# A change to a kernel

A Trainium2 kernel in Tile for eight cores. Each change is traced through the code before it is run; then its result is given, and at the end why.

## The inputs

From the reference program:

~~~python
kernel_name = 'mk_seq_postln_d1_jaxref_r8_73e5c8'
~~~

The reference program's inputs, by name, type and shape, before any split over the cores:

~~~text
L0_attn_x: bfloat16 [2, 1024, 256]
L0_attn_w_dkv: bfloat16 [256, 64]
L0_attn_w_kr: bfloat16 [256, 64]
L0_attn_w_uk: bfloat16 [64, 2048]
L0_attn_w_uv: bfloat16 [64, 2048]
L0_attn_w_dq: bfloat16 [256, 192]
L0_attn_w_qr: bfloat16 [192, 1024]
L0_attn_w_uq: bfloat16 [192, 2048]
L0_attn_w_o: bfloat16 [2048, 256]
L0_ffn_w1: bfloat16 [682, 256]
L0_ffn_w3: bfloat16 [682, 256]
L0_ffn_w2: bfloat16 [256, 682]
~~~

## The kernel

This version passes the check below.

~~~python
import numpy as np
import ml_dtypes
from contextlib import ExitStack
import concourse.bass as bass
import concourse.tile as tile
from concourse import mybir
BF = mybir.dt.bfloat16
HF = mybir.dt.float16
F32 = mybir.dt.float32
ACT = mybir.ActivationFunctionType
ALU = mybir.AluOpType
AX = mybir.AxisListType
S = 1024
D = 256
TOK = 256
HID = 682
HS = 86
SHIFT = 70.0
SCALE = float(1.0 / np.sqrt(np.float32(192.0)))
EPS = 1e-5
R_LO = float(np.exp(-80.0))
R_HI = float(np.exp(70.0))
BIAS = -SHIFT
ALL8 = ("core_a", "core_b", "hbm")
def input_shard_spec():
    return {
        "L0_attn_x": ("core_a", None, None),
        "L0_attn_w_uq": (None, ALL8),
        "L0_attn_w_uk": (None, ALL8),
        "L0_attn_w_uv": (None, ALL8),
        "L0_attn_w_o": (ALL8, None),
        "L0_ffn_w2": (ALL8, None),
    }
def _tables():
    inv = 1.0 / 10000.0 ** (np.arange(0, 64, 2, dtype=np.float32) / 64.0)
    ang = np.arange(S, dtype=np.float32)[:, None] * inv[None, :].astype(np.float32)
    cc = np.repeat(np.cos(ang).T, 2, axis=0)
    ss = np.repeat(np.sin(ang).T, 2, axis=0)
    ss[0::2] *= -1.0
    full = np.stack([np.concatenate([cc, cc]), np.concatenate([ss, ss])], axis=1)
    keys = np.concatenate([full[0:64, 0], full[0:64, 1]], axis=0)
    return np.ascontiguousarray(full).astype(np.float16), np.ascontiguousarray(keys).astype(np.float16)
def kernel(tc: tile.TileContext, ins: dict, outs: list) -> None:
    nc = tc.nc
    x = ins["L0_attn_x"]
    g = lambda n: ins["L0_attn_" + n]
    f = lambda n: ins["L0_ffn_" + n]
    out = outs[0]
    groups = [list(range(8))]
    full_np, keys_np = _tables()
    table = nc.inline_tensor(full_np, name="rope_tab")
    ktable = nc.inline_tensor(keys_np, name="rope_keys")
    eye_h = nc.inline_tensor(np.eye(128, dtype=np.float16), name="eye_h")
    eye_b = nc.inline_tensor(np.eye(128, dtype=ml_dtypes.bfloat16), name="eye_b")
    mk = np.ones((8, 128), np.float32)
    mk[7, 0:6] = 0.0
    mask_t = nc.inline_tensor(mk, name="mask_t")
    with ExitStack() as es:
        cp = es.enter_context(tc.sbuf_pool(name="const", bufs=1))
        wp = es.enter_context(tc.sbuf_pool(name="work", bufs=2))
        qp = es.enter_context(tc.sbuf_pool(name="qp", bufs=4))
        ppool = es.enter_context(tc.sbuf_pool(name="pt", bufs=5))
        psS = es.enter_context(tc.psum_pool(name="psS", bufs=2))
        psB = es.enter_context(tc.psum_pool(name="psB", bufs=1))
        xb = [cp.tile([128, 4, 256], BF, name=f"xb{i}") for i in range(2)]
        eyeb = cp.tile([128, 128], BF, name="eyeb")
        eyeh = cp.tile([128, 128], HF, name="eyeh")
        wuqs = cp.tile([96, 2, 256], BF, name="wuqs")
        wuks = cp.tile([64, 256], BF, name="wuks")
        wk = cp.tile([128, 2, 128], BF, name="wk")
        wdq = cp.tile([128, 2, 192], BF, name="wdq")
        kt = cp.tile([128, S], HF, name="kt")
        qt = cp.tile([128, 2, TOK], HF, name="qt")
        cols = ((0, 256), (256, 640), (640, 1024))
        wqr = [cp.tile([96, 2, hi - lo], BF, name=f"wqr{lo}") for lo, hi in cols]
        wqrs = [cp.tile([96, 2, hi - lo], BF, name=f"wqrs{lo}") for lo, hi in cols]
        wuvs = cp.tile([64, 256], BF, name="wuvs")
        wos = cp.tile([128, 2, 256], BF, name="wos")
        w13 = cp.tile([HS, 2, 256], BF, name="w13")
        w2s = cp.tile([32, 688], BF, name="w2s")
        xo = cp.tile([128, 2, 256], BF, name="xo")
        mask = cp.tile([128, 1], F32, name="mask")
        nc.sync.dma_start(out=xb[0][:], in_=x[0, 0:512].rearrange("(t p) d -> p t d", p=128))
        nc.scalar.dma_start(out=eyeb[:], in_=eye_b[:, :])
        nc.sync.dma_start(out=xb[1][:], in_=x[0, 512:1024].rearrange("(t p) d -> p t d", p=128))
        nc.scalar.dma_start(out=wuqs[:], in_=g("w_uq").rearrange("(r p) n -> p r n", p=96))
        nc.scalar.dma_start(out=wuks[:], in_=g("w_uk")[:, :])
        nc.sync.dma_start(out=wk[:, :, 0:64], in_=g("w_kr").rearrange("(c p) n -> p c n", p=128))
        nc.scalar.dma_start(out=wdq[:], in_=g("w_dq").rearrange("(c p) n -> p c n", p=128))
        nc.sync.dma_start(out=wk[:, :, 64:128], in_=g("w_dkv").rearrange("(c p) n -> p c n", p=128))
        nc.sync.dma_start(out=wqr[0][:], in_=g("w_qr")[:, 0:256].rearrange("(r p) n -> p r n", p=96))
        nc.sync.dma_start(out=kt[:, 0:512], in_=ktable[:, 0:512])
        nc.sync.dma_start(out=kt[:, 512:1024], in_=ktable[:, 512:1024])
        pid = nc.sync.partition_id()
        off = (pid % 4) * TOK
        nc.sync.dma_start(out=qt[:], in_=table[:, :, bass.ds(off, TOK)])
        hoff = nc.s_assert_within(pid * HS - (pid // 7) * 6, 0, HID - HS,
                                  skip_runtime_bounds_check_because="pid <= 7, and pid // 7 takes the last slice back to HID - HS")
        nc.sync.dma_start(out=wqr[1][:], in_=g("w_qr")[:, 256:640].rearrange("(r p) n -> p r n", p=96))
        nc.gpsimd.memset(w2s[:, 602:608], 0.0)
        for i, n in enumerate(("w1", "w3")):
            nc.sync.dma_start(out=w13[:, i, :], in_=f(n)[bass.ds(hoff, HS), :])
        nc.sync.dma_start(out=wqr[2][:], in_=g("w_qr")[:, 640:1024].rearrange("(r p) n -> p r n", p=96))
        nc.sync.dma_start(out=w2s[:, 0:602], in_=f("w2")[:, 0:602])
        nc.sync.dma_start(out=w2s[:, 608:688], in_=f("w2")[:, 602:682])
        nc.sync.dma_start(out=mask[:], in_=mask_t[bass.ds(pid, 1), :].rearrange("a p -> p a"))
        nc.sync.dma_start(out=wuvs[:], in_=g("w_uv")[:, :])
        nc.sync.dma_start(out=wos[:], in_=g("w_o").rearrange("(h p) n -> p h n", p=128))
        nc.sync.dma_start(out=eyeh[:], in_=eye_h[:, :])
        nc.sync.dma_start(out=xo[:], in_=x[0, bass.ds(off, TOK), :].rearrange("(t p) d -> p t d", p=128))
        mhalf = cp.tile([128, 1], F32, name="mhalf")
        nc.gpsimd.memset(mhalf[:], -0.5)
        ones = cp.tile([128, 128], F32, name="ones")
        nc.gpsimd.memset(ones[:], 1.0)
        z = cp.tile([128, 512], BF, name="z")
        nc.vector.memset(z[:], 0.0)
        warm = cp.tile([128, 1], F32, name="warm")
        nc.scalar.activation(warm[:], mhalf[:], ACT.Exp)
        es.enter_context(tc.manual_schedule(engines={mybir.EngineType.PE, mybir.EngineType.Activation, mybir.EngineType.DVE, mybir.EngineType.Pool}))
        def s_tile(dt=F32):
            return psS.tile([128, 2, 512], dt, name="ps_s")
        def bank(tag, shape, dt=F32):
            return psB.tile(shape, dt, name="ps_" + tag)
        def keep_warm(n, tag):
            zp = bank(tag, [128, 512])
            for _ in range(n):
                nc.tensor.matmul(zp[:], z[:, 0:128], z[:], start=True, stop=True)
        keep_warm(8, "C")
        pid_pe = nc.tensor.partition_id()
        off_pe = (pid_pe % 4) * TOK
        def swap(dst, src, eng):
            d = dst.rearrange("p (i two) -> p i two", two=2)
            v = src.rearrange("p (i two) -> p i two", two=2)
            for b in range(2):
                eng.tensor_copy(d[:, :, b], v[:, :, 1 - b])
        wks = cp.tile([128, 2, 128], BF, name="wks")
        for c in range(2):
            nc.gpsimd.tensor_copy(wks[:, c, 0:64], wk[:, c, 0:64])
            swap(wks[:, c, 64:128], wk[:, c, 0:64], nc.gpsimd)
        def swap_qr(i):
            for r in range(2):
                swap(wqrs[i][:, r], wqr[i][:, r], nc.gpsimd)
        swap_qr(0)
        wqk_all = cp.tile([96, 8, 256], HF, name="wqk_all")
        wvo_all = cp.tile([128, 8, 256], HF, name="wvo_all")
        wqk_own = cp.tile([96, 256], HF, name="wqk_own")
        tT = cp.tile([128, 512], BF, name="tT")
        xT = cp.tile([128, 2, S], BF, name="xT")
        def x_t(n):
            for c in range(2):
                p = s_tile(BF)[:, 0, :] if n == 0 else bank("AO"[c], [128, 512], BF)[:]
                for t in range(4):
                    nc.tensor.transpose(p[:, t * 128:(t + 1) * 128], xb[n][:, t, c * 128:(c + 1) * 128], eyeb[:])
                (nc.scalar.copy if c else nc.vector.tensor_copy)(xT[:, c, n * 512:(n + 1) * 512], p)
        x_t(0)
        p = bank("L", [128, 512], BF)
        for h in range(2):
            for r in range(2):
                nc.tensor.transpose(p[:, h * 192 + r * 96:h * 192 + r * 96 + 96], wuqs[:, r, h * 128:(h + 1) * 128], eyeb[0:96, 0:96])
        for h in range(2):
            nc.tensor.transpose(p[:, 384 + h * 64:448 + h * 64], wuks[:, h * 128:(h + 1) * 128], eyeb[0:64, 0:64])
        nc.vector.tensor_copy(tT[:], p[:])
        x_t(1)
        p = bank("L", [96, 2, 128])
        for h in range(2):
            for r in range(2):
                nc.tensor.matmul(p[:, r, h * 64:h * 64 + 64], tT[:, h * 192 + r * 96:h * 192 + r * 96 + 96],
                                 tT[:, 384 + h * 64:448 + h * 64], start=True, stop=True)
        nc.vector.tensor_copy(wqk_own[:], p[:].rearrange("p r n -> p (r n)"))
        with tc.collective(replica_groups=groups, shared_outs=[wqk_all[:]], sems=1) as cc:
            inc = cc.remote_dma_broadcast_einops(wqk_all[:], wqk_own[:], remote_sem=cc.sems[0], repeat="R p f -> S p R f")
            cc.wait_inc(cc.sems[0], inc, acquire=[wqk_all[:]])
        swap_qr(1)
        swap_qr(2)
        kn = cp.tile([128, S], HF, name="kn")
        pk = [s_tile()[:, 0, :] for _ in range(2)]
        for n in range(2):
            for c in range(2):
                nc.tensor.matmul(pk[n], wks[:, c, :], xT[:, c, n * 512:(n + 1) * 512], start=c == 0, stop=c == 1)
        ta = wp.tile([128, S], HF, name="kta")
        def rope_k(n):
            c = slice(n * 512, (n + 1) * 512)
            nc.vector.tensor_tensor(out=ta[:, c], in0=pk[n], in1=kt[:, c], op=ALU.mult)
            nc.vector.tensor_tensor(out=kn[0:64, c], in0=ta[0:64, c], in1=ta[64:128, c], op=ALU.add)
        rope_k(0)
        rope_k(1)
        cq = cp.tile([96, 2, TOK], HF, name="cq")
        pc = bank("A", [96, 2, 256])
        for m in range(2):
            for c in range(2):
                nc.tensor.matmul(pc[:, m, :], wdq[:, c, m * 96:m * 96 + 96], xT[:, c, bass.ds(off_pe, TOK)], start=c == 0, stop=c == 1)
        nc.scalar.copy(cq[:], pc[:])
        pl = [bank(t, [128, 512])[:] for t in "OC"]
        for n in range(2):
            for c in range(2):
                nc.tensor.matmul(pl[n], wk[:, c, :], xT[:, c, n * 512:(n + 1) * 512], start=c == 0, stop=c == 1)
            nc.scalar.copy(kn[64:128, n * 512:(n + 1) * 512], pl[n][64:128])
        v1 = cp.tile([128, 8, 65], HF, name="v1")
        nc.gpsimd.memset(v1[:, :, 64:65], 1.0)
        def values():
            pv = bank("C", [128, 8, 64])
            for t in range(8):
                for c in range(2):
                    nc.tensor.matmul(pv[:, t, :], xT[:, c, t * 128:(t + 1) * 128], wk[:, c, 64:128], start=c == 0, stop=c == 1)
            nc.scalar.copy(v1[:, :, 0:64], pv[:])
        qh = [cp.tile([128, 2, 2, 128], HF, name=f"qh{j}") for j in range(8)]
        def rope_q(j, tag="A"):
            part_j = 0 if j < 2 else 1 if j < 5 else 2
            lo = j * 128 - cols[part_j][0]
            ab = bank(tag, [128, 2, 256])
            for k, w in enumerate((wqr[part_j], wqrs[part_j])):
                for r in range(2):
                    nc.tensor.matmul(ab[:, k, :], w[:, r, lo:lo + 128], cq[:, r, :], start=r == 0, stop=r == 1)
            if j == 3:
                src = qp.tile([128, 2, 256], HF, name="qab")
                nc.scalar.copy(src[:], ab[:])
            else:
                src = ab
            tq = qp.tile([128, 2, 256], HF, name="qta")
            nc.vector.tensor_tensor(out=tq[:], in0=src[:], in1=qt[:], op=ALU.mult)
            for i in range(2):
                t = tq[i * 64:i * 64 + 64].rearrange("p k (b q) -> p k b q", b=2)
                (nc.vector if j < 2 else nc.gpsimd).tensor_tensor(out=qh[j][0:64, :, i, :], in0=t[:, 0], in1=t[:, 1], op=ALU.add)
        partners = {}
        def rope_mm(j, copy):
            part_j = 1 if j < 5 else 2
            lo = j * 128 - cols[part_j][0]
            a = bank("A", [128, 256])
            for r in range(2):
                nc.tensor.matmul(a[:], wqr[part_j][:, r, lo:lo + 128], cq[:, r, :], start=r == 0, stop=r == 1)
            ab = qp.tile([128, 2, 256], HF, name="qab")
            copy(ab[:, 0], a[:])
            for i in range(2):
                nc.sync.dma_start(out=ab[i::2, 1], in_=ab[1 - i::2, 0])
            partners[j] = ab
        def rope_fin(j):
            tq = qp.tile([128, 2, 256], HF, name="qta")
            nc.vector.tensor_tensor(out=tq[:], in0=partners[j][:], in1=qt[:], op=ALU.mult)
            for i in range(2):
                t = tq[i * 64:i * 64 + 64].rearrange("p k (b q) -> p k b q", b=2)
                (nc.vector if j in (4, 5, 6) else nc.gpsimd).tensor_tensor(out=qh[j][0:64, :, i, :], in0=t[:, 0], in1=t[:, 1], op=ALU.add)
        def lat_q(j, tag="L"):
            pq = bank(tag, [128, 2, 128])
            for r in range(2):
                nc.tensor.matmul(pq[:], wqk_all[:, j, r * 128:(r + 1) * 128], cq[:, r, :], start=r == 0, stop=r == 1)
            copy = nc.scalar.copy if j < 1 else nc.vector.tensor_copy
            for i in range(2):
                copy(qh[j][64:128, :, i, :], pq[i * 64:i * 64 + 64])
        olat = [cp.tile([128, 8, 2, 64], HF, name=f"olat{b}") for b in range(2)]
        rsum = cp.tile([128, 2, 8, 2], F32, name="rsum")
        pts, pos, accs, oTs = {}, {}, {}, {}
        def chunk(i):
            return i // 16, (i // 2) % 8, i % 2
        def scores(i):
            b, j, kh = chunk(i)
            ps = psS.tile([128, 4, 256], F32, name="ps_s")
            for kb in range(4):
                kk = (kh * 4 + kb) * 128
                nc.tensor.matmul(ps[:, kb, :], kn[:, kk:kk + 128], qh[j][:, b].rearrange("p i q -> p (i q)"), start=True, stop=True)
            pt = ppool.tile([128, 4, 2, 128], BF, name="ptile")
            nc.scalar.activation(pt[:].rearrange("p k i q -> p k (i q)"), ps[:], ACT.Exp, bias=BIAS, scale=SCALE)
            pts[i] = pt
        def pv(i):
            b, j, kh = chunk(i)
            if kh == 0:
                pos[0] = bank("A" if i == 30 else "O", [128, 2, 65])
            po = pos[0]
            pt = pts.pop(i)
            for u in range(2):
                for kb in range(4):
                    nc.tensor.matmul(po[:, u, :], pt[:, kb, u, :], v1[:, kh * 4 + kb, :], start=kh == 0 and kb == 0 and u == 0, stop=kh == 1 and kb == 3 and u == 1)
            if kh == 1:
                normalize(po, b, j)
        def normalize(po, b, j):
            l = rsum[:, b, j, :]
            nc.vector.reciprocal(l, po[:, :, 64])
            nc.vector.tensor_tensor(out=olat[b][:, j], in0=po[:, :, 0:64], in1=l.unsqueeze(2).to_broadcast([128, 2, 64]), op=ALU.mult)
        def o_t(b, js, tag):
            p = bank(tag, [128, len(js), 128], HF)
            for u, j in enumerate(js):
                nc.tensor.transpose(p[:, u, :], olat[b][:, j].rearrange("p h l -> p (h l)"), eyeh[:])
            oT = wp.tile([128, len(js), 128], HF, name=f"oT{len(js)}")
            nc.vector.tensor_copy(oT[:], p[:])
            for u, j in enumerate(js):
                oTs[b, j] = oT[:, u, :]
        def proj(b, js):
            if js[0] == 0:
                accs[b] = bank("C", [128, 256])
                nc.tensor.matmul(accs[b][:], eyeb[:], xo[:, b, :], start=True, stop=False)
            for j in js:
                nc.tensor.matmul(accs[b][:], oTs.pop((b, j)), wvo_all[:, j, :], start=False, stop=j == 7)
        sc = cp.tile([128, 8], F32, name="sc")
        neg = cp.tile([128, 3], F32, name="neg")
        part = cp.tile([128, 3], F32, name="part")
        part_all = cp.tile([128, 8, 3], F32, name="part_all")
        up_own = cp.tile([128, 344], BF, name="up_own")
        up_all = cp.tile([128, 8, 344], BF, name="up_all")
        dn_own = cp.tile([128, 192], BF, name="dn_own")
        dn_all = cp.tile([128, 8, 192], BF, name="dn_all")
        nc.gpsimd.memset(dn_own[:, 160:192], 0.0)
        w13T = cp.tile([128, 4, 768], BF, name="w13T")
        nc.gpsimd.memset(w13T[:, :, 688:768], 0.0)
        wuvT = cp.tile([128, 128], BF, name="wuvT")
        wvo_own = cp.tile([128, 256], HF, name="wvo_own")
        q13 = cp.tile([HS, 2, 256], BF, name="q13")
        q2 = cp.tile([32, 688], BF, name="q2")
        def gather(dst, src):
            with tc.collective(replica_groups=groups, shared_outs=[dst[:]], sems=1) as cc:
                inc = cc.remote_dma_broadcast_einops(dst[:], src[:], remote_sem=cc.sems[0], repeat="R p f -> S p R f")
                cc.wait_inc(cc.sems[0], inc, acquire=[dst[:]])
        nc.gpsimd.memset(part[:], 0.0)
        def abs_sum(i):
            src, n = ((w13[:, 0, :], HS), (w13[:, 1, :], HS), (w2s[:], 32))[i]
            with nc.allow_low_precision(reason="fp32 sums"):
                nc.vector.tensor_reduce(part[0:n, i:i + 1], src, axis=AX.X, op=ALU.add, apply_absolute_value=True)
            if i == 2:
                nc.gpsimd.tensor_scalar(out=part[:, 0:2], in0=part[:, 0:2], scalar1=mask[:, 0:1], scalar2=None, op0=ALU.mult)
                gather(part_all, part)
        def wvo_a():
            p = bank("C", [128, 128], BF)
            for h in range(2):
                nc.tensor.transpose(p[:, h * 64:h * 64 + 64], wuvs[:, h * 128:(h + 1) * 128], eyeb[0:64, 0:64])
            nc.vector.tensor_copy(wuvT[:], p[:])
        def wvo_b():
            p = bank("C", [128, 256])
            for h in range(2):
                nc.tensor.matmul(p[h * 64:h * 64 + 64, :], wuvT[:, h * 64:h * 64 + 64], wos[:, h, :], start=True, stop=True)
            nc.vector.tensor_copy(wvo_own[:], p[:])
            gather(wvo_all, wvo_own)
        tot = cp.tile([128, 3], F32, name="tot")
        def totals():
            nc.vector.tensor_reduce(tot[:], part_all[:].rearrange("p r k -> p k r"), axis=AX.X, op=ALU.add)
        def scales():
            p3 = bank("C", [128, 3])
            nc.tensor.matmul(p3[:], ones[:], tot[:], start=True, stop=True)
            nc.vector.tensor_scalar(out=sc[:, 0:3], in0=p3[:], scalar1=1.0 / (HID * D), scalar2=None, op0=ALU.mult)
            nc.vector.tensor_scalar(out=sc[:, 3:6], in0=sc[:, 0:3], scalar1=0.5, scalar2=None, op0=ALU.mult)
            nc.vector.tensor_scalar(out=neg[:], in0=sc[:, 0:3], scalar1=-0.5, scalar2=None, op0=ALU.mult)
            nc.vector.tensor_tensor(out=sc[:, 6:7], in0=sc[:, 0:1], in1=sc[:, 1:2], op=ALU.mult)
            nc.vector.tensor_tensor(out=sc[:, 6:7], in0=sc[:, 6:7], in1=sc[:, 5:6], op=ALU.mult)
        los = [cp.tile([128, n], BF, name=f"lo{i}") for i, n in enumerate((256, 256, 688))]
        his = [cp.tile([128, n], BF, name=f"hi{i}") for i, n in enumerate((256, 256, 688))]
        q_ops = ((w13[:, 0, :], q13[:, 0, :], HS), (w13[:, 1, :], q13[:, 1, :], HS), (w2s[:], q2[:], 32))
        def quant(i, step):
            src, dst, n = q_ops[i]
            lo, hi = los[i][0:n], his[i][0:n]
            if step == 0:
                nc.vector.tensor_scalar(out=lo, in0=src, scalar1=neg[0:n, i:i + 1], scalar2=None, op0=ALU.is_lt)
            elif step == 1:
                nc.vector.tensor_scalar(out=hi, in0=src, scalar1=sc[0:n, 3 + i:4 + i], scalar2=None, op0=ALU.is_gt)
            else:
                nc.vector.tensor_tensor(out=dst, in0=hi, in1=lo, op=ALU.subtract)
        def ffn_a():
            p = bank("L", [128, 4, HS], BF)
            for i in range(2):
                for c in range(2):
                    nc.tensor.transpose(p[:, c * 2 + i, :], q13[:, i, c * 128:(c + 1) * 128], eyeb[0:HS, 0:HS])
            nc.vector.tensor_copy(up_own[:], p[:].rearrange("p a b -> p (a b)"))
            gather(up_all, up_own)
            for a in range(4):
                nc.gpsimd.tensor_copy(w13T[:, a, 0:688].rearrange("p (r h) -> p r h", r=8), up_all[:, :, a * HS:(a + 1) * HS])
        def ffn_b():
            p = bank("L", [128, 6, 32], BF)
            for k in range(6):
                m = min(128, 688 - k * 128)
                nc.tensor.transpose(p[0:m, k, :], q2[:, k * 128:k * 128 + m], eyeb[0:32, 0:32])
            nc.vector.tensor_copy(dn_own[:, 0:160], p[:, 0:5, :].rearrange("p a b -> p (a b)"))
            nc.vector.tensor_copy(dn_own[0:48, 160:192], p[0:48, 5, :])
            gather(dn_all, dn_own)
        epsb = cp.tile([128, 1], F32, name="epsb")
        nc.gpsimd.memset(epsb[:], EPS)
        def act_table(func):
            junk = wp.tile([128, 1], F32, name="junk")
            nc.scalar.activation(junk[:], ones[:, 0:1], func)
        def ln_stats(src, on_act=False):
            st = wp.tile([128, 6], F32, name="st")
            mv = wp.tile([128, 2], F32, name="mv")
            nc.vector.bn_stats(st[:], src)
            nc.vector.bn_aggr(mv[:], st[:])
            rs = wp.tile([128, 1], F32, name="rs")
            if on_act:
                sd = wp.tile([128, 1], F32, name="sd")
                nc.scalar.activation(sd[:], mv[:, 1:2], ACT.Sqrt, bias=epsb[:])
                nc.vector.reciprocal(rs[:], sd[:])
                return mv, rs
            ve = wp.tile([128, 1], F32, name="ve")
            nc.vector.tensor_scalar(out=ve[:], in0=mv[:, 1:2], scalar1=EPS, scalar2=None, op0=ALU.add)
            nc.gpsimd.tensor_tensor(out=rs[:], in0=ve[:], in1=mhalf[:, 0:1], op=ALU.pow)
            return mv, rs
        def ln_apply(dst, src, mv, rs):
            nc.vector.tensor_scalar(out=dst, in0=src, scalar1=mv[:, 0:1], scalar2=rs[:], op0=ALU.subtract, op1=ALU.mult)
        every = [cp.tile([128, 8, 256], BF, name=f"every{b}") for b in range(2)]
        y = [cp.tile([128, 256], BF, name=f"y{b}") for b in range(2)]
        flag = cp.tile([128, 1], F32, name="flag")
        flag_all = cp.tile([128, 8, 1], F32, name="flag_all")
        st8 = {}
        def t_stats(b, on_act=False):
            st8[b, "ln"] = ln_stats(accs[b][:], on_act)
        def t_apply(b):
            x1h = wp.tile([128, 256], HF, name="x1h")
            ln_apply(x1h[:], accs[b][:], *st8[b, "ln"])
            st8[b, "x1h"] = x1h
        def t_tr(b):
            x1T = wp.tile([128, 2, 128], HF, name="x1T")
            p = bank("L", [128, 2, 128], HF)
            for c in range(2):
                nc.tensor.transpose(p[:, c, :], st8[b, "x1h"][:, c * 128:(c + 1) * 128], eyeh[:])
            nc.vector.tensor_copy(x1T[:], p[:])
            st8[b, "x1T"] = x1T
            st8[b, "gT"] = wp.tile([128, 6, 128], BF, name="gT")
        def t_up(b, n, wide, tag="A"):
            x1T = st8[b, "x1T"]
            p = s_tile()[:, :, 0:256] if wide else bank(tag, [128, 2, 256])[:]
            for kk in range(2):
                k = n * 2 + kk
                for i in range(2):
                    for c in range(2):
                        nc.tensor.matmul(p[:, i, kk * 128:(kk + 1) * 128], w13T[:, c * 2 + i, k * 128:(k + 1) * 128], x1T[:, c, :], start=c == 0, stop=c == 1)
            th = qp.tile([128, 256], F32, name="th")
            st8[b, n] = p, th
            nc.scalar.activation(th[:], p[:, 0, :], ACT.Tanh, scale=sc[:, 3:4])
        def t_gate(b, n):
            (p, th), gT = st8[b, n], st8[b, "gT"]
            nc.vector.scalar_tensor_tensor(out=th[:], in0=th[:], scalar=1.0, in1=p[:, 0, :], op0=ALU.add, op1=ALU.mult)
            nc.vector.scalar_tensor_tensor(out=gT[:, 2 * n:2 * n + 2, :].rearrange("p k t -> p (k t)"), in0=th[:], scalar=sc[:, 6:7], in1=p[:, 1, :], op0=ALU.mult, op1=ALU.mult)
        def t_down(b, on_act=False, order=range(6)):
            gT = st8[b, "gT"]
            p = bank("L", [128, 256])
            nc.tensor.matmul(p[:], eyeh[:], st8[b, "x1h"][:], start=True, stop=False)
            for k in order:
                nc.tensor.matmul(p[:], gT[:, k, :], dn_all[:, :, k * 32:(k + 1) * 32], start=False, stop=k == order[-1])
            st8[b, "p2"], st8[b, "ln2"] = p, ln_stats(p[:], on_act)
        def t_out(b):
            ln_apply(y[b][:], st8[b, "p2"][:], *st8[b, "ln2"])
        def flags():
            ok = wp.tile([128, 16, 2], F32, name="ok")
            l = rsum[:].rearrange("p b j i -> p (b j i)")
            o = ok[:].rearrange("p a b -> p (a b)")
            nc.vector.tensor_scalar(out=o, in0=l, scalar1=R_LO, scalar2=None, op0=ALU.is_ge)
            nc.vector.scalar_tensor_tensor(out=o, in0=l, scalar=R_HI, in1=o, op0=ALU.is_le, op1=ALU.mult)
            with nc.allow_low_precision(reason="0 or 1"):
                nc.vector.tensor_reduce(flag[:], o, axis=AX.X, op=ALU.min)
        def send(b, parts=1):
            rows = out[:, :, :].flatten_outer_dims().rearrange("(r b p) n -> b p r n", r=8, b=2)[b]
            n = 128 // parts
            cuts = [slice(i * n, (i + 1) * n) for i in range(parts)]
            with tc.collective(replica_groups=groups, shared_outs=[every[b][:]], sems=parts) as cc:
                incs = [cc.remote_dma_broadcast_einops(every[b][c], y[b][c], remote_sem=m, repeat="R p f -> S p R f") for c, m in zip(cuts, cc.sems)]
                for c, m, inc in zip(cuts, cc.sems, incs):
                    cc.wait_inc(m, inc, acquire=[every[b][c]])
            for c in cuts:
                nc.sync.dma_start(out=rows[c], in_=every[b][c])
        rope_q(0)
        lat_q(0)
        rope_q(1, "O")
        values()
        scores(0)
        lat_q(1)
        abs_sum(0)
        scores(1)
        rope_q(2)
        abs_sum(1)
        fill = {
            0: [(lat_q, 2), (rope_q, 3)], 1: [(lat_q, 3), (rope_mm, 4, nc.scalar.copy)], 2: [(rope_mm, 5, nc.vector.tensor_copy), (abs_sum, 2), (wvo_a,)],
            3: [(lat_q, 4), (rope_fin, 4)], 4: [(rope_mm, 6, nc.scalar.copy), (wvo_b,)], 5: [(lat_q, 5), (rope_fin, 5)],
            6: [(rope_mm, 7, nc.vector.tensor_copy), (totals,)], 7: [(lat_q, 6), (rope_fin, 6)], 8: [(scales,)], 9: [(rope_fin, 7), (lat_q, 7), (quant, 0, 0)],
            10: [(o_t, 0, (0, 1), "A"), (quant, 0, 1), (quant, 0, 2)], 11: [(proj, 0, (0, 1)), (quant, 1, 0), (quant, 1, 1)],
            12: [(o_t, 0, (2, 3), "A"), (quant, 1, 2)], 13: [(proj, 0, (2, 3)), (ffn_a,), (quant, 2, 0)], 14: [(o_t, 0, (4, 5), "A"), (quant, 2, 1)],
            15: [(proj, 0, (4, 5)), (quant, 2, 2)], 16: [(ffn_b,)],
            17: [(o_t, 0, (6, 7), "A")], 18: [(proj, 0, (6, 7)), (t_stats, 0)], 19: [(t_apply, 0)], 20: [(o_t, 1, (0, 1), "A")],
            22: [(t_tr, 0), (proj, 1, (0, 1))], 23: [(t_up, 0, 0, False, "A")],
            24: [(t_up, 0, 1, False, "L"), (t_gate, 0, 0)], 25: [(t_up, 0, 2, False, "A"), (t_gate, 0, 1)], 26: [(o_t, 1, (2, 3), "L"), (t_gate, 0, 2)],
            27: [(t_down, 0), (proj, 1, (2, 3))], 28: [(o_t, 1, (4, 5), "A")], 29: [(proj, 1, (4, 5)), (t_out, 0), (send, 0)],
        }
        for i in range(32):
            if i + 2 < 32:
                scores(i + 2)
            late = i != 31 and (i % 2 or i == 30)
            if late:
                pv(i)
            for fn, *a in fill.get(i, ()):
                fn(*a)
            if not late:
                pv(i)
        act_table(ACT.Sqrt)
        o_t(1, (6, 7), "L")
        proj(1, (6, 7))
        keep_warm(7, "O")
        t_stats(1, True)
        act_table(ACT.Tanh)
        t_apply(1)
        t_tr(1)
        flags()
        gather(flag_all, flag)
        x1T, gT = st8[1, "x1T"], st8[1, "gT"]
        hs, ths, h3s = [], [], {}
        for n in range(3):
            hs.append([s_tile()[:, 0, 0:256] if n < 2 else bank("A", [128, 256])[:], bank("OCL"[n], [128, 256])[:]])
        for n, i in ((0, 0), (1, 0), (0, 1), (2, 0), (2, 1), (1, 1)):
            h = hs[n][i]
            for kk in range(2):
                k = n * 2 + kk
                for c in range(2):
                    nc.tensor.matmul(h[:, kk * 128:(kk + 1) * 128], w13T[:, c * 2 + i, k * 128:(k + 1) * 128], x1T[:, c, :], start=c == 0, stop=c == 1)
        for n in range(3):
            h = hs[n]
            th = qp.tile([128, 256], BF, name="thb")
            nc.scalar.activation(th[:], h[0], ACT.Tanh, scale=sc[:, 3:4])
            ths.append(th)
        def gate_a(n):
            nc.vector.scalar_tensor_tensor(out=ths[n][:], in0=ths[n][:], scalar=1.0, in1=hs[n][0], op0=ALU.add, op1=ALU.mult)
        def gate_b(n):
            o = gT[:, 2 * n:2 * n + 2, :].rearrange("p k t -> p (k t)")
            if n in h3s:
                nc.vector.tensor_tensor(out=o, in0=ths[n][:], in1=h3s[n][:], op=ALU.mult)
            else:
                nc.vector.scalar_tensor_tensor(out=o, in0=ths[n][:], scalar=sc[:, 6:7], in1=hs[n][1], op0=ALU.mult, op1=ALU.mult)
        gate_a(0)
        gate_a(1)
        for n in (2, 1):
            h3s[n] = qp.tile([128, 256], BF, name="h3s")
            nc.scalar.activation(h3s[n][:], hs[n][1], ACT.Copy, scale=sc[:, 6:7])
        act_table(ACT.Sqrt)
        gate_b(0)
        gate_a(2)
        gate_b(2)
        gate_b(1)
        good = wp.tile([128, 1], F32, name="good")
        nc.vector.tensor_reduce(good[:], flag_all[:, :, 0], axis=AX.X, op=ALU.min)
        t_down(1, True, (0, 1, 4, 5, 2, 3))
        pg = bank("C", [1, 1])
        nc.tensor.matmul(pg[:], good[:], ones[:, 0:1], start=True, stop=True)
        t_out(1)
        ngood = cp.tile([1, 1], mybir.dt.int32, name="ngood")
        nc.vector.tensor_copy(ngood[:], pg[:])
        send(1, 2)
        count = nc.values_load(ngood[0:1, 0:1], min_val=0, max_val=128)
        with tc.If(count < 128):
            for b in range(2):
                for j in range(8):
                    po = bank("O", [128, 2, 65])
                    for i in range(2):
                        ps = s_tile()
                        for n in range(2):
                            nc.tensor.matmul(ps[:, n, :], qh[j][:, b, i, :], kn[:, n * 512:(n + 1) * 512], start=True, stop=True)
                        mx = wp.tile([128, 1], F32, name="mx")
                        nc.vector.tensor_reduce(mx[:], ps[:].rearrange("p n k -> p (n k)"), axis=AX.X, op=ALU.max)
                        nm = wp.tile([128, 1], F32, name="nm")
                        nc.vector.tensor_scalar(out=nm[:], in0=mx[:], scalar1=-SCALE, scalar2=None, op0=ALU.mult)
                        pe = wp.tile([128, 8, 128], BF, name="pe")
                        nc.scalar.activation(pe[:].rearrange("p k q -> p (k q)"), ps[:].rearrange("p n k -> p (n k)"), ACT.Exp, bias=nm[:], scale=SCALE)
                        pp = bank("A", [128, 8, 128], BF)
                        for kb in range(8):
                            nc.tensor.transpose(pp[:, kb, :], pe[:, kb, :], eyeb[:])
                        pt = wp.tile([128, 8, 128], BF, name="pt2")
                        nc.vector.tensor_copy(pt[:], pp[:])
                        for kb in range(8):
                            nc.tensor.matmul(po[:, i, :], pt[:, kb, :], v1[:, kb, :], start=kb == 0, stop=kb == 7)
                    normalize(po, b, j)
                for m in range(4):
                    o_t(b, (2 * m, 2 * m + 1), "L")
                    proj(b, (2 * m, 2 * m + 1))
                t_stats(b)
                t_apply(b)
                t_tr(b)
                for n in range(3):
                    t_up(b, n, False)
                    t_gate(b, n)
                t_down(b)
                t_out(b)
                send(b)
~~~

## The check

Each version is built for the chip and then run in the instruction-level simulator with its race detector on. The run must end, and the outputs must be finite and agree with the reference within bounds. A version can fail by a data race, a semaphore race, a deadlock, NaN or inf, wrong values, a read of memory that it has not written, or a refusal by the build. The simulator fills memory that was never written with NaN and refuses most reads of bytes that still belong to an earlier tile. Tile gives a tile its slot at its first write; tiles of one tag take their slots in the order in which the code first writes them, while other ready work may be reordered; a deadlock over slots is found when the kernel is built.

## Change 1, to the kernel above

~~~diff
--- before.py
+++ after.py
@@ -285,7 +285,7 @@
                 oTs[b, j] = oT[:, u, :]
         def proj(b, js):
             if js[0] == 0:
-                accs[b] = bank("C", [128, 256])
+                accs[b] = bank("CL"[b], [128, 256])
                 nc.tensor.matmul(accs[b][:], eyeb[:], xo[:, b, :], start=True, stop=False)
             for j in js:
                 nc.tensor.matmul(accs[b][:], oTs.pop((b, j)), wvo_all[:, j, :], start=False, stop=j == 7)
@@ -408,28 +408,33 @@
             nc.vector.tensor_copy(x1T[:], p[:])
             st8[b, "x1T"] = x1T
             st8[b, "gT"] = wp.tile([128, 6, 128], BF, name="gT")
-        def t_up(b, n, wide, tag="A"):
+        def t_up(b, n, i, tag):
             x1T = st8[b, "x1T"]
-            p = s_tile()[:, :, 0:256] if wide else bank(tag, [128, 2, 256])[:]
+            if i == 0:
+                st8[b, n] = bank(tag, [128, 2, 256]), qp.tile([128, 256], F32, name="th")
+            p, th = st8[b, n]
             for kk in range(2):
                 k = n * 2 + kk
-                for i in range(2):
-                    for c in range(2):
-                        nc.tensor.matmul(p[:, i, kk * 128:(kk + 1) * 128], w13T[:, c * 2 + i, k * 128:(k + 1) * 128], x1T[:, c, :], start=c == 0, stop=c == 1)
-            th = qp.tile([128, 256], F32, name="th")
-            st8[b, n] = p, th
-            nc.scalar.activation(th[:], p[:, 0, :], ACT.Tanh, scale=sc[:, 3:4])
+                for c in range(2):
+                    nc.tensor.matmul(p[:, i, kk * 128:(kk + 1) * 128], w13T[:, c * 2 + i, k * 128:(k + 1) * 128], x1T[:, c, :], start=c == 0, stop=c == 1)
+            if i == 1:
+                nc.scalar.activation(th[:], p[:, 0, :], ACT.Tanh, scale=sc[:, 3:4])
         def t_gate(b, n):
             (p, th), gT = st8[b, n], st8[b, "gT"]
             nc.vector.scalar_tensor_tensor(out=th[:], in0=th[:], scalar=1.0, in1=p[:, 0, :], op0=ALU.add, op1=ALU.mult)
             nc.vector.scalar_tensor_tensor(out=gT[:, 2 * n:2 * n + 2, :].rearrange("p k t -> p (k t)"), in0=th[:], scalar=sc[:, 6:7], in1=p[:, 1, :], op0=ALU.mult, op1=ALU.mult)
-        def t_down(b, on_act=False, order=range(6)):
+        def t_down(b, ks, tag, on_act=False):
             gT = st8[b, "gT"]
-            p = bank("L", [128, 256])
-            nc.tensor.matmul(p[:], eyeh[:], st8[b, "x1h"][:], start=True, stop=False)
-            for k in order:
-                nc.tensor.matmul(p[:], gT[:, k, :], dn_all[:, :, k * 32:(k + 1) * 32], start=False, stop=k == order[-1])
-            st8[b, "p2"], st8[b, "ln2"] = p, ln_stats(p[:], on_act)
+            if (b, "down") not in st8:
+                st8[b, "down"] = [bank(tag, [128, 256]), 6]
+                nc.tensor.matmul(st8[b, "down"][0][:], eyeh[:], st8[b, "x1h"][:], start=True, stop=False)
+            p = st8[b, "down"][0]
+            for k in ks:
+                st8[b, "down"][1] -= 1
+                nc.tensor.matmul(p[:], gT[:, k, :], dn_all[:, :, k * 32:(k + 1) * 32], start=False, stop=st8[b, "down"][1] == 0)
+            if st8[b, "down"][1] == 0:
+                del st8[b, "down"]
+                st8[b, "p2"], st8[b, "ln2"] = p, ln_stats(p[:], on_act)
         def t_out(b):
             ln_apply(y[b][:], st8[b, "p2"][:], *st8[b, "ln2"])
         def flags():
@@ -468,9 +473,9 @@
             12: [(o_t, 0, (2, 3), "A"), (quant, 1, 2)], 13: [(proj, 0, (2, 3)), (ffn_a,), (quant, 2, 0)], 14: [(o_t, 0, (4, 5), "A"), (quant, 2, 1)],
             15: [(proj, 0, (4, 5)), (quant, 2, 2)], 16: [(ffn_b,)],
             17: [(o_t, 0, (6, 7), "A")], 18: [(proj, 0, (6, 7)), (t_stats, 0)], 19: [(t_apply, 0)], 20: [(o_t, 1, (0, 1), "A")],
-            22: [(t_tr, 0), (proj, 1, (0, 1))], 23: [(t_up, 0, 0, False, "A")],
-            24: [(t_up, 0, 1, False, "L"), (t_gate, 0, 0)], 25: [(t_up, 0, 2, False, "A"), (t_gate, 0, 1)], 26: [(o_t, 1, (2, 3), "L"), (t_gate, 0, 2)],
-            27: [(t_down, 0), (proj, 1, (2, 3))], 28: [(o_t, 1, (4, 5), "A")], 29: [(proj, 1, (4, 5)), (t_out, 0), (send, 0)],
+            21: [(t_tr, 0)], 22: [(t_up, 0, 0, 0, "A")], 23: [(t_up, 0, 0, 1, "A")], 24: [(t_up, 0, 1, 0, "L"), (t_gate, 0, 0)], 25: [(t_up, 0, 1, 1, "L")],
+            26: [(t_up, 0, 2, 0, "A"), (t_gate, 0, 1)], 27: [(t_up, 0, 2, 1, "A"), (proj, 1, (0, 1))], 28: [(t_down, 0, (0, 1, 2, 3), "C"), (t_gate, 0, 2)],
+            29: [(t_down, 0, (4, 5), "C"), (o_t, 1, (2, 3, 4, 5), "A")], 31: [(proj, 1, (2, 3, 4, 5)), (t_out, 0), (send, 0)],
         }
         for i in range(32):
             if i + 2 < 32:
@@ -483,7 +488,7 @@
             if not late:
                 pv(i)
         act_table(ACT.Sqrt)
-        o_t(1, (6, 7), "L")
+        o_t(1, (6, 7), "A")
         proj(1, (6, 7))
         keep_warm(7, "O")
         t_stats(1, True)
@@ -527,7 +532,7 @@
         gate_b(1)
         good = wp.tile([128, 1], F32, name="good")
         nc.vector.tensor_reduce(good[:], flag_all[:, :, 0], axis=AX.X, op=ALU.min)
-        t_down(1, True, (0, 1, 4, 5, 2, 3))
+        t_down(1, (0, 1, 4, 5, 2, 3), "L", True)
         pg = bank("C", [1, 1])
         nc.tensor.matmul(pg[:], good[:], ones[:, 0:1], start=True, stop=True)
         t_out(1)
@@ -564,8 +569,9 @@
                 t_apply(b)
                 t_tr(b)
                 for n in range(3):
-                    t_up(b, n, False)
+                    t_up(b, n, 0, "A")
+                    t_up(b, n, 1, "A")
                     t_gate(b, n)
-                t_down(b)
+                t_down(b, range(6), "A")
                 t_out(b)
                 send(b)
~~~

### Trace

1. The diff, hunk by hunk.
 - `proj`: `accs[b]` moves from tag `ps_C` to `"CL"[b]`, so `accs[0]` is on `ps_C` and `accs[1]` on `ps_L`.
 - `t_up`: takes `i` and `tag`. The tile and `th` are made at `i == 0`, and the Tanh is issued at `i == 1`.
 - `t_down`: takes `ks` and `tag`, and keeps `[tile, 6]` under `st8[b, "down"]` across calls.
 - `fill`: steps 20 to 31 are rearranged; `o_t` is called once with four head pairs (new tag `oT4`).
 - After the loop: `o_t(1, (6, 7), "A")` instead of `"L"`.
 - Tail: `t_down(1, ..., "L", True)`.
 - Fallback under `tc.If(count < 128)`: two `t_up` calls per `n` on `"A"`, and `t_down` on `"A"`.

2. PSUM budget. `psS` has 2 buffers of `[128, 2, 512]` F32, which is 4 KiB or two banks each, so four banks. `psB` has `bufs=1` with tags A, O, C and L, so four banks. That makes eight of the eight banks the Trainium skill gives per partition. No tag is added, so each of A, O, C and L has exactly one live tile at a time.

3. `t_up` split. Is a partial sum lost when i=0 and i=1 are issued a step apart in one bank? Each group is the pair c=0 (start), c=1 (stop), issued back to back: for n=0, kk=0, i=0 it writes columns 0-127 and finishes. The Trainium skill says that `first_mm` clears bits over the bank, not data, so the later start for i=1 leaves the finished i=0 values in place. Nothing adds to them afterwards. Closed.

4. Gate order in `fill`. `t_up(0,0,1)` at 23 precedes `t_gate(0,0)` at 24; 25 precedes 26; 27 precedes 28. The `th` tile is first written at its i=1 call, in the order n=0, 1, 2, over four buffers. Every read has an earlier write.

5. `t_down` for b=0. At 28, `ks` 0..3 read `gT[:, 0:4]`, written by gates n=0 (24) and n=1 (26); the counter goes 6 to 2. At 29, `ks` 4, 5 read the part written by gate n=2 at 28; the counter reaches 0, the last matmul has `stop=True`, and the key is deleted. The group starts once on `eyeh` and is alone in bank C. For b=1 the key is new, and in the fallback it is new again because of the `del`.

6. Tag C in the main path. `accs[0]` is last read by `t_apply(0)` at 19. The `t_down` tile comes at 28 and is last read by `t_out(0)` at 31. Then come `hs[1][1]` and `pg` in the tail. Each first write follows the previous tile's last read in program order, so no cycle arises.

7. Tag L in the main path. `t_tr(0)` at 21 is copied at once. `t_up(0,1)` runs at 24 and 25 with its gate at 26. `accs[1]` is opened by `proj(1,(0,1))` at 27 and lives to `t_apply(1)` in the tail. Does anything write L in between? Step 28 uses C, 29 uses C and A, 31 only adds to `accs[1]`, and the post-loop `o_t(1,(6,7))` uses A. Then `t_tr(1)`, `hs[2][1]` and `t_down(1)` follow in turn. The move of that post-loop call to A fits the longer life of `accs[1]`.

8. Tag A in the main path. `o_t` at 20; `t_up(0,0)` at 22 and 23 with its gate at 24; `t_up(0,2)` at 26 and 27 with its gate at 28; `o_t` of four head pairs at 29; `pv(30)` at 30, normalized at 31; `o_t(1,(6,7))` after the loop; `hs[2][0]`. All are in sequence. The four-pair tile is 4*128*2 = 1024 bytes, inside a bank. `olat[1]` for j=5 is finished by chunk 27, before step 29. `oT4` adds only 2 KiB of SBUF.

9. Fallback, which is built whether or not it is taken. Its unchanged lines are `o_t(b, (2 * m, 2 * m + 1), "L")` and `proj(b, (2 * m, 2 * m + 1))` for m in 0..3. With b=0:
 - m=0: `o_t` writes L and copies it out; `proj` opens `accs[0]` on C.
 - m=1..3: `o_t` reuses L after each copy, while `accs[0]` sits on C.
 This pass is clean. `t_tr` on L, the `t_up` calls on A and `t_down` on A then follow gate by gate.

10. Fallback with b=1.
 - m=0: `o_t(1,(0,1),"L")` transposes into L and copies to `oT2`. `proj(1,(0,1))` has `js[0] == 0`, so `accs[1] = bank("L", ...)`; its first write waits only on that copy and takes the single L slot.
 - m=1: `o_t(1,(2,3),"L")` asks for a new L tile. Its first write is a PE transpose, which needs the slot that `accs[1]` holds.
 Can `accs[1]` be released first? Its later accessors are the PE matmuls of `proj(1,(2,3))`, `(4,5)` and `(6,7)`, then `t_stats(1)` and `t_apply(1)`. The matmul of `proj(1,(2,3))` reads `oTs[1,2]`, which is copied from the very tile the transpose is waiting to write.

11. Could reordering break the cycle? No: `proj(1,(2,3))` depends on the data of the blocked transpose, and the release of `accs[1]` depends on `proj(1,(2,3))`. The cycle is transpose → slot L → release of `accs[1]` → proj matmul → `oT2` copy → transpose. A second L buffer would open it, but `psB` has `bufs=1`. The manual PE order also puts the transpose first.

12. Weighing. The main path closes at every tag. The b=1 fallback pass needs two live tiles in the one-slot tag `ps_L`, on every schedule and whatever the data, because the slots of the conditional block are allocated when the kernel is built. The forecast is a slot deadlock found at the build, before any run.

Verdict before the run: it deadlocks (chance of passing: 3 in 100).

### Result

The version deadlocked.

~~~text
concourse.bass_interp.DeadlockException: Deadlock detected!
Tile ps_L_2375 (needed by I-2376, InstMatmult from kernel.py::281) is waiting for a slot of tag 'ps_L' (without tag= or offset=, a tile's tag is its name) of pool 'psB' (bufs=1); all of that tag's slots are held by ps_L_2371.
If the tiles on a line above must be live at the same time, raise bufs= for their tag or give some of them another tag.
Core 0, ins I-2377, InstMatmult from kernel.py::281 deadlocked waiting for instruction I-2376, InstMatmult from kernel.py::281 to start in instruction I-2377
Core 0, ins I-2379, InstTensorCopy from kernel.py::283 deadlocked waiting for instruction I-2377, InstMatmult from kernel.py::281 to complete in instruction I-2379
Core 0, ins I-2379, InstTensorCopy from kernel.py::283 deadlocked waiting for instruction I-2376, InstMatmult from kernel.py::281 to complete in instruction I-2379
Core 0, ins I-2380, InstMatmult from kernel.py::291 deadlocked waiting for instruction I-2379, InstTensorCopy from kernel.py::283 to complete in instruction I-2380
Core 0, ins I-2380, InstMatmult from kernel.py::291 deadlocked waiting for instruction I-2377, InstMatmult from kernel.py::281 to start in instruction I-2380
Core 0, ins I-2381, InstMatmult from kernel.py::291 deadlocked waiting for instruction I-2379, InstTensorCopy from kernel.py::283 to complete in instruction I-2381
Core 0, ins I-2381, InstMatmult from kernel.py::291 deadlocked waiting for instruction I-2380, InstMatmult from kernel.py::291 to start in instruction I-2381
Core 0, ins I-2383, InstMatmult from kernel.py::281 deadlocked waiting for instruction I-2376, InstMatmult from kernel.py::281 to start in instruction I-2383
Core 0, ins I-2383, InstMatmult from kernel.py::281 deadlocked waiting for instruction I-2381, InstMatmult from kernel.py::291 to start in instruction I-2383
Core 0, ins I-2384, InstMatmult from kernel.py::281 deadlocked waiting for instruction I-2376, InstMatmu
~~~

## Trying a fix

Step 10 found this: ps_L_2375, needed by the transpose I-2376 (line 281), is the m=1 `o_t` tile; the holder ps_L_2371 is `accs[1]`. I-2379 is the copy, I-2380 the `proj` matmul. The fallback `o_t` needs a tag free beside both accumulators: "A".

~~~diff
--- before.py
+++ after.py
@@ -564,5 +564,5 @@
                     normalize(po, b, j)
                 for m in range(4):
-                    o_t(b, (2 * m, 2 * m + 1), "L")
+                    o_t(b, (2 * m, 2 * m + 1), "A")
                     proj(b, (2 * m, 2 * m + 1))
                 t_stats(b)
~~~

In the fallback `pp` on A is copied out before the first `o_t`, and each `o_t` is copied before the next, so A is free while `accs[1]` keeps L. `t_tr` takes L after `t_apply`; `t_up` and `t_down` follow on A, gate by gate, and `t_out` ends the last A tile before the next use. No tag or bank is added. The main path, hidden so far by the build failure, traces clean; a race there is the remaining risk. Chance of passing: 92 in 100.

The patched version passed the check.

The pass confirms that the build no longer deadlocks over `ps_L` and that the main path, with the whole change kept, passes. It does not show the fallback's values if that arm was not taken, and the patched version was not run on a chip. The patch cures the fault. It gives up only the separate bank of the fallback's `o_t`, which now shares `ps_A` with `pp` and with the tiles of `t_up` and `t_down`. Tag "O", free after the last `normalize`, is another choice.

## Why change 1 failed

The deciding rule is one slot per tag with `bufs=1`, which stands in the code of `psB` and in the message: a tile that stays live may not share its tag with one that its own later matmuls need and that is first written while it is live.

Before the change the same `o_t` line was safe on "L", because `accs` of both halves lay on `ps_C`.

On a chip. The build stops while the instructions are being ordered, so no program exists and nothing reaches a chip.

The trace in hindsight. The forecast was right, by the real cause. Step 10 decided it, and step 11 closes the cycle. One small slip: step 1 says "steps 20 to 31 are rearranged", but step 20 keeps `(o_t, 1, (0, 1), "A")`; the changed entries lie in 21 to 31. The counts recomputed hold: 4 + 4 = 8 banks, 4*128*2 = 1024 bytes for the four-pair tile, and 2 KiB for two `oT4` buffers. The patched version's pass bears out the main-path tag checks of steps 6 to 8. Whether the fallback gives right values when its arm is taken is not shown by any printed run.

To carry over. When an accumulator that lives across a loop moves to another one-slot PSUM tag, list every write to that tag during its life in every caller of the shared helper, including a conditional fallback, which is scheduled at build too.
